# A change to a kernel

A Trainium2 kernel in raw Bass. Each change is traced through the code before it is run; then its result is given, and at the end why.

## The inputs

The reference program's inputs, by name, type and shape:

~~~text
L0_attn_x: float32 [1, 2048, 128]
L0_attn_Wq: float32 [128, 128]
L0_attn_Wk: float32 [128, 128]
L0_attn_Wv: float32 [128, 256]
L0_attn_Wg: float32 [128, 256]
L0_attn_Wgk1: float32 [128, 16]
L0_attn_Wgk2: float32 [16, 128]
L0_attn_bgk2: float32 [128]
L0_attn_Wo: float32 [256, 128]
L0_attn_g_norm_weight: float32 [64]
L0_ffn_Wr: float32 [128, 8]
L0_ffn_br: float32 [8]
L0_ffn_W1: float32 [8, 128, 512]
L0_ffn_b1: float32 [8, 512]
L0_ffn_W2: float32 [8, 512, 128]
L0_ffn_b2: float32 [8, 128]
~~~

## The kernel

This version passes the check below. Parts that the changes do not touch are left out, as marked.

~~~python
from contextlib import ExitStack
import concourse.bass as bass
from concourse import mybir
F32 = mybir.dt.float32
I32 = mybir.dt.int32
U32 = mybir.dt.uint32
ACT = mybir.ActivationFunctionType
ALU = mybir.AluOpType
AX_X = mybir.AxisListType.X
P = 128
HEADS = 4
EPS = 1e-5
GATE_NORMALIZER = 16.0
GROUP = 512
SAFE = 80.0
TOP = 2
AHEAD = 6
def build(nc, x, Wq, Wk, Wv, Wg, Wgk1, Wgk2, bgk2, Wo, g_norm, Wr, br, W1, b1, W2, b2, out):
    _, N, D = x.shape
    R = Wgk1.shape[1]
    DV = Wv.shape[1]
    E = Wr.shape[1]
    H = W1.shape[2]
    dk = P // HEADS
    dv = DV // HEADS
    T = N // P
    NG = N // GROUP
    TG = GROUP // P
    MID = P // 2 - 1
    HC = H // P
    DVC = DV // P
    NB = T // 2
    CAP = N + P
    ROW = D + 2
# ... lines 35 to 38 left out
    rows = nc.dram_tensor("expert_rows", [E * CAP, ROW], F32, kind="Internal").ap()
    results = nc.dram_tensor("expert_results", [TOP * N, D], F32, kind="Internal").ap()
    with ExitStack() as ctx:
        def sb(name, shape, dt=F32):
            return ctx.enter_context(nc.sbuf_tensor(name, shape, dt))
        def sem(name):
            return ctx.enter_context(nc.semaphore(name))
        x_sb = sb("x_sb", [P, T, D])
        wq_sb = sb("wq_sb", [P, P])
        wk_sb = sb("wk_sb", [P, P])
        wv_sb = sb("wv_sb", [P, DV])
        wg_sb = sb("wg_sb", [P, DV])
# ... lines 51 to 55 left out
        wr_sb = sb("wr_sb", [P, E])
        br_sb = sb("br_sb", [P, E])
# ... lines 58 to 60 left out
        b2_sb = sb("b2_sb", [P, E, D])
        ident = sb("ident", [P, P])
        causal = sb("causal", [P, P])
# ... lines 64 to 70 stand in the diff
        expert_row = sb("expert_row", [P, E])
# ... lines 72 to 74 left out
        xT = sb("xT", [P, N])
        wgk1T = sb("wgk1T", [R, P])
        wgk = sb("wgk", [P, P])
        wo_sb = sb("wo_sb", [P, DVC, D])
# ... lines 79 to 88 left out
        tile_decay = sb("tile_decay", [P, T])
        qm = sb("qm", [P, N])
        km = sb("km", [P, N])
        soft, zb = qm, km
# ... lines 93 to 109 stand in the diff
        lstd = sb("lstd", [P, 2, 1])
        rstd = sb("rstd", [P, 2, 1])
        x1T = sb("x1T", [P, 2, P])
        xr = sb("xr", [P, T, TOP, ROW])
        score = sb("score", [P, T, E])
# ... lines 115 to 118 left out
        hit = sb("hit", [P, T, E])
        so_far = sb("so_far", [P, T + 1, E])
# ... lines 121 to 123 left out
        place = sb("place", [P, T, E])
        placed = sb("placed", [P, T, TOP, E])
        slot_f = sb("slot_f", [P, T, TOP])
        slot = sb("slot", [P, T, TOP], U32)
        count = sb("count", [1, E])
# ... lines 129 to 139 left out
        xg = sb("xg", [P, AHEAD, ROW])
        w1_buf = [m[:, n * H:(n + 1) * H] for m in (km, qm) for n in range(AHEAD // 2)]
# ... lines 142 to 154 stand in the diff
        worst = sb("worst", [1, 1])
        wide_flag = sb("wide_flag", [1, 1], I32)
# ... lines 157 to 163 stand in the diff
        s_gatew = sem("gate_weights_loaded")
# ... lines 165 to 170 left out
        s_seed = sem("constants_zeroed")
        s_const = sem("constants_made")
        s_dinit = sem("vector_buffers_set")
        s_job = sem("projection_in_psum")
        s_jact = sem("act_emptied_bank")
# ... lines 176 to 193 left out
        s_flag = sem("range_flag_ready")
# ... lines 195 to 221 stand in the diff
        s_topat = sem("top_indices_found")
# ... lines 223 to 225 left out
        s_sofar = sem("running_hits_done")
# ... lines 227 to 230 left out
        s_weight = sem("weights_done")
        s_place0 = sem("places_taken")
        s_placed = sem("places_picked")
        s_slotf = sem("slots_as_float")
        s_slot = sem("slots_done")
        s_xcopy = sem("second_rows_copied")
        s_pad = sem("rows_padded")
        s_scat = sem("rows_scattered")
        s_tab = sem("table_step")
        s_table = sem("table_done")
        s_xg = [sem(f"rows_gathered{u}") for u in range(AHEAD)]
        s_w1 = [sem(f"w1_gathered{u}") for u in range(AHEAD)]
# ... lines 243 to 245 left out
        s_hb = sem("hidden_upper_in_psum")
# ... lines 247 to 253 left out
        s_ysum = [sem(f"results_loaded{g}") for g in range(NG)]
        s_acc0 = sem("first_result_added")
        s_acc = sem("second_result_added")
        s_fst = sem("final_stats")
# ... lines 258 to 263 stand in the diff
        jobs += [("wgk1T", 0, "dve"), ("wgk", 0, "dve")]
        jobs += [("z", g, "dve") for g in range(NG)]
        jobs += [("v", g, "dve") for g in range(NG)]
# ... lines 267 to 275 left out
        def bank_of(kind, g):
            return bank[at[kind, g] % 8]
        n_act = sum(j[2] == "act" for j in jobs)
# ... lines 279 to 281 left out
        def wide(ap, n):
# ... lines 283 to 298 stand in the diff
            for g in range(NG):
                sp.dma_start(x_sb[:, g * TG:(g + 1) * TG, :], x_tok[:, g * TG:(g + 1) * TG, :]).then_inc(s_x[g], 16)
            sp.dma_start(wv_sb[:, :], Wv).then_inc(s_vgw, 16)
# ... lines 302 to 306 left out
            for e in range(E):
                sp.dma_start(rows[e * CAP:(e + 1) * CAP, :].rearrange("(n p) c -> p n c", p=P),
                             pad_row[:, :].unsqueeze(1).to_broadcast([P, CAP // P, ROW])).then_inc(s_pad, 16)
            sp.dma_start(w2_sb[:, :, :].rearrange("p e (j d) -> p e j d", d=D),
# ... lines 311 to 328 stand in the diff
                sp.dma_start(ysum[:, g * TG:(g + 1) * TG, :],
                             results[g * GROUP * TOP:(g + 1) * GROUP * TOP, :].rearrange("(t p k) d -> p t (k d)", p=P, k=TOP)).then_inc(s_ysum[g], 16)
            for g in range(NG):
                sp.wait_ge(s_result, (g + 1) * TG)
                sp.dma_start(out_tok[:, g * TG:(g + 1) * TG, :], result[:, g * TG:(g + 1) * TG, :]).then_inc(s_stored, 16)
            sp.wait_ge(s_stored, 16 * NG)
        @block.gpsimd
        def _(pool):
# ... lines 337 to 350 stand in the diff
                                     base=0, pattern=[[1, P]], channel_multiplier=-1))
            const(pool.affine_select(out=before[:, :], in_=before[:, :], compare_op=ALU.is_ge, fill=0.0,
                                     base=-1, pattern=[[1, P]], channel_multiplier=-1))
            def count_up(ap, pattern, base, channel):
                const(pool.iota(ap, pattern=pattern, base=base, channel_multiplier=channel,
# ... lines 356 to 362 stand in the diff
            count_up(slot_id[:, :], [[1, SLOTS]], 0, 0)
            count_up(xr[:, :, :, ROW - 1], [[TOP * P, T], [1, TOP]], 0, TOP)
            for g in range(NG):
# ... lines 366 to 368 left out
                pool.wait_ge(s_jact, emptied(at["k", g])[1])
                pool.tensor_tensor(km[:, c], kT[:, c], ek[:, g % 2, :], ALU.mult).then_inc(s_km, 1)
# ... lines 371 to 405 stand in the diff
                    pool.wait_ge(s_out[u], (i // 3) * 16)
                pool.tensor_copy(dest[:, u:u + 1], xg[:, i % AHEAD, ROW - 1:ROW]).then_inc(s_dest, 1)
                pool.wait_ge(s_dest, i + 1)
                pool.wait_ge(s_yw, i + 1)
                pool.indirect_dma_start(out=results[:, :], in_=yw[:, u, :], in_offset=None,
                                        bounds_check=TOP * N - 1, oob_is_err=False,
                                        out_offset=bass.IndirectOffsetOnAxis(ap=dest[:, u:u + 1], axis=0)
# ... lines 413 to 418 stand in the diff
            act.dma_start(wgk2_sb[:, :], Wgk2).then_inc(s_gatew, 16)
# ... lines 420 to 455 left out
            for g in range(NG + 1):
# ... lines 457 to 460 left out
                if g < NG:
# ... lines 462 to 468 stand in the diff
            with act.If(too_wide):
                act.wait_ge(s_kc, NG)
                act.wait_ge(s_qc, NG)
# ... lines 472 to 487 stand in the diff
                act.activation(lstd[:, b, :], mv[:, b, 1:2], ACT.Ln, bias=eps_sb[:, :]).then_inc(s_lstd, 1)
                act.wait_ge(s_lstd, t + 1)
                if t >= 2:
                    act.wait_ge(s_x1, t - 1)
# ... lines 492 to 530 stand in the diff
                if not peeled or i >= 3:
                    act.wait_ge(s_hb, i - 2)
                act.activation(xgT[:, u, :], bank[7][:, 0:P], ACT.Copy).then_inc(s_gT, 1)
            def hidden_lower(i, u, peeled):
# ... lines 535 to 538 left out
                for j in range(HC // 2):
                    act.activation(hT[:, u, j, :], bank[2 * u][:, j * P:(j + 1) * P], ACT.Relu,
                                   bias=b1_sb[:, bass.ds(e * HC + j, 1)]).then_inc(s_hTa, 1)
# ... lines 542 to 547 left out
            for g in range(NG):
                t = slice(g * TG, (g + 1) * TG)
                act.wait_ge(s_fmv, (g + 1) * TG)
# ... lines 551 to 556 stand in the diff
            dve.memset(ones[:, :], 1.0).then_inc(s_dinit, 1)
# ... lines 558 to 564 stand in the diff
            for g in range(NG):
                dve.wait_ge(s_job, at["xT", g] + 1)
                dve.tensor_copy(xT[:, g * GROUP:(g + 1) * GROUP], bank_of("xT", g)).then_inc(s_jdve, 1)
# ... lines 568 to 580 left out
            def log_decays(g):
# ... lines 582 to 585 left out
                dve.wait_ge(s_jdve, emptied(at["z", g])[1])
# ... lines 587 to 593 stand in the diff
                if g >= 2:
                    dve.wait_ge(s_eq, 2 * (g - 1))
                dve.tensor_tensor(tiles(dist[:, g % 2, :]), cg, wide(cg[:, :, MID], P), ALU.subtract).then_inc(s_dist0, 1)
# ... lines 597 to 631 left out
            with dve.If(too_wide):
# ... lines 633 to 652 left out
                dve.memset(qm[:, :], 1.0 / dk).then_inc(s_turn, 1)
                dve.memset(km[:, :], 1.0).then_inc(s_turn, 1)
# ... lines 655 to 663 stand in the diff
                dve.bn_stats(stats[:, b, :], res[:, b, :]).then_inc(s_st, 1)
                dve.wait_ge(s_st, t + 1)
# ... lines 666 to 707 stand in the diff
                for t in (2 * b, 2 * b + 1):
                    dve.max(top8[:, t, :], score[:, t, :]).then_inc(s_top, 1)
# ... lines 710 to 726 left out
            def weigh(b):
                tt = slice(2 * b, 2 * b + 2)
                dve.wait_ge(s_egap, b + 1)
                dve.tensor_scalar(wsum[:, tt], egap[:, tt], 1.0, None, ALU.add).then_inc(s_wsum, 1)
                dve.wait_ge(s_wsum, b + 1)
# ... lines 732 to 740 stand in the diff
                dve.wait_ge(s_place0, b + 1)
                for k in range(TOP):
                    dve.tensor_tensor(placed[:, tt, k, :], hot[:, tt, k, :], place[:, tt, :], ALU.mult).then_inc(s_placed, 1)
                dve.wait_ge(s_placed, TOP * (b + 1))
                dve.tensor_reduce(slot_f[:, tt, :], placed[:, tt, :, :], AX_X, ALU.add).then_inc(s_slotf, 1)
# ... lines 746 to 784 stand in the diff
                ins.then_inc(s_tab, 1)
                dve.wait_ge(s_tab, step[0])
# ... lines 787 to 824 left out
            for i in range(SLOTS):
                if i + 1 < SLOTS:
                    es[i + 1] = hidden_upper(i + 1, (i + 1) % 3, True)
# ... lines 828 to 835 stand in the diff
                for n in range(g * TG, (g + 1) * TG):
                    dve.bn_stats(fstats[:, n, :], acc[:, n, :]).then_inc(s_fst, 1)
# ... lines 838 to 848 stand in the diff
            def job(kind, g):
                i = at[kind, g]
# ... lines 851 to 866 left out
                elif kind == "span":
                    pe.wait_ge(s_widest, 1)
                    last = nc.tensor.transpose(b[0:1, 0:P], widest[:, :], ident[:, :])
                elif kind == "wgk":
                    pe.wait_ge(*emptied(at["wgk1T", 0]))
                    last = mm(b[:, 0:P], wgk1T[:, :], wgk2_sb[:, :], start=True, stop=True)
                elif kind == "z":
                    pe.wait_ge(*emptied(at["xT", g]))
                    pe.wait_ge(*emptied(at["wgk", 0]))
                    last = mm(b[:, :], wgk[:, :], xT[:, c], start=True, stop=True)
                elif kind in ("q", "k"):
# ... lines 878 to 890 stand in the diff
            pe.wait_ge(s_jact, n_act)
# ... lines 892 to 894 left out
            with pe.If(too_wide):
                with pe.Fori(0, dv) as v:
                    turn = v * V_STEPS + 1
                    pe.wait_ge(s_turn, turn + 1)
                    for t in range(T):
                        last = mm(bank[t // TG][:, (t % TG) * P:(t % TG + 1) * P],
                                  v_col[:, t, :, :].rearrange("p h k -> p (h k)"), ident[:, :], start=True, stop=True)
# ... lines 902 to 908 stand in the diff
            def scores(t):
                g = t // TG
# ... lines 911 to 915 left out
                if t:
                    pe.wait_ge(s_aT, t)
                for h in range(HEADS):
# ... lines 919 to 1014 stand in the diff
                pe.wait_ge(s_xg[i % AHEAD], (i // AHEAD + 1) * 16)
# ... lines 1016 to 1071 left out
~~~

## The check

Each version is built for the chip and then run in the instruction-level simulator with its race detector on. The run must end, and the outputs must be finite and agree with the reference within bounds. A version can fail by a data race, a semaphore race, a deadlock, NaN or inf, wrong values, a read of memory that it has not written, or a refusal by the build. The simulator fills memory that was never written with NaN and refuses most reads of bytes that still belong to an earlier tile. The race detector takes semaphore waits and drains, with what follows from them, as order. Queue order serves between TensorE's matmuls and transposes, except in the row-tile case below; on another engine it does not order a compute instruction's write after an earlier compute instruction's read, whatever the distance. It also counts as data races, when nothing orders them, two engines on one PSUM bank and 32-partition quadrant, reads included; two matmuls from different row tiles of one tiling mode into one bank and quadrant; and two Pool instructions in which different Q7 cores both read or both write the same 16 partitions, the cores being counted from each operand's start partition. A wait on an engine's compute instruction covers its earlier compute instructions. Most reads of SBUF or PSUM bytes last written under another tensor's name are refused, padding included.

## Change 1, to the kernel above

~~~diff
--- before.py
+++ after.py
@@ -64,7 +64,8 @@
         keep = sb("keep", [P, P], I32)
         before = sb("before", [P, P])
         ones = sb("ones", [P, P])
-        head_mask = sb("head_mask", [P, HEADS, dv])
+        head_pick = sb("head_pick", [P, HEADS])
+        block_ones = sb("block_ones", [P, P])
         seg = sb("seg", [P, GROUP])
         eps_sb = sb("eps_sb", [P, 1])
         expert_id = sb("expert_id", [P, E])
@@ -93,17 +94,15 @@
         qc = sb("qc", [P, N])
         kc = sb("kc", [P, N])
         v_sb = sb("v_sb", [P, T, DV])
-        gate = sb("gate", [P, T, DV])
+        gate = sb("gate", [P, DVC, N])
         aT = sb("aT", [P, 2, HEADS, P])
         kcT = sb("kcT", [P, 2, P])
         state = sb("state", [P, 2, DV])
-        state_bd = sb("state_bd", [P, 2, HEADS, dv])
-        sq = sb("sq", [P, 2, DV])
-        ms = sb("ms", [P, 2, HEADS])
-        lrms = sb("lrms", [P, 2, HEADS])
-        rrms = sb("rrms", [P, 2, HEADS])
-        og = sb("og", [P, 2, DV])
-        oT = sb("oT", [P, 2, DVC, P])
+        sq = sb("sq", [P, 2, DVC, P])
+        lrms = sb("lrms", [P, DVC, P])
+        rrms = sb("rrms", [P, 2, DVC, P])
+        rgate = sb("rgate", [P, 2, DVC, P])
+        ogT = sb("ogT", [P, 2, DVC, P])
         res = sb("res", [P, 2, D])
         stats = sb("stats", [P, 2, 6])
         mv = sb("mv", [P, 2, 2])
@@ -142,13 +141,14 @@
         xgT, yb, yw = (kT[:, 3 * D * n:3 * D * (n + 1)].rearrange("p (u d) -> p u d", d=D) for n in range(3))
         hT = gT[:, 0:3 * H].rearrange("p (u j t) -> p u j t", j=HC, t=P)
         dest = sb("dest", [P, 3], U32)
-        ysum = gate[:, :, :]
+        ysum = gate[:, :, :].rearrange("p c n -> p (c n)").rearrange("p (t d) -> p t d", d=TOP * D)
         assert DV == TOP * D
         acc = xT[:, :].rearrange("p (t d) -> p t d", d=D)
         fstats = sb("fstats", [P, T, 6])
         fmv = sb("fmv", [P, T, 2])
         flog = sb("flog", [P, T])
         frstd = sb("frstd", [P, T])
+        fshift = sb("fshift", [P, T])
         result = x_sb
         span = sb("span", [P, 2, T])
         widest = sb("widest", [P, 1])
@@ -157,7 +157,6 @@
         decay, outer, states, q_states = qm, km, kc, kc
         v_col = xr[:, :, 0, 0:D].rearrange("p t (h k) -> p t h k", k=dk)
         v_heads = v_sb[:, :, :].rearrange("p t (h v) -> p t h v", v=dv)
-        head_pick = head_mask[:, :, 0]
         psum = ctx.enter_context(nc.psum_tensor("psum", [P, 8, 512], F32))
         bank = [psum[:, i, :] for i in range(8)]
         s_x = [sem(f"x_loaded{g}") for g in range(NG)]
@@ -195,27 +194,22 @@
         s_turn = sem("general_path_turn")
         s_a = sem("scores_in_psum")
         s_aT = sem("scores_masked")
-        s_kt = sem("kc_transposed")
+        s_act_bank = sem("act_bank_written")
+        s_dve_bank = sem("dve_bank_written")
         s_kcT = sem("kc_copied")
-        s_kv = sem("state_update_in_psum")
         s_state = sem("state_updated")
-        s_bd = sem("state_expanded")
         s_o = sem("o_in_psum")
         s_sq = sem("o_squared")
-        s_ms = sem("square_sum_done")
         s_lrms = sem("log_rms_done")
         s_rr = sem("rrms_done")
+        s_rg = sem("gate_over_rms_done")
         s_og = sem("o_gated")
-        s_ot = sem("o_transposed")
-        s_oT = sem("oT_copied")
-        s_y = sem("shared_bank_written")
         s_res = sem("residual_done")
         s_st = sem("stats_done")
         s_mv = sem("mean_var_done")
         s_lstd = sem("log_std_done")
         s_rstd = sem("rstd_done")
         s_x1 = sem("x1_done")
-        s_xt = sem("x1_transposed")
         s_x1T = sem("x1T_copied")
         s_score = sem("score_kept")
         s_top = sem("top8_found")
@@ -258,6 +252,7 @@
         s_fmv = sem("final_mean_var")
         s_flog = sem("final_log")
         s_frs = sem("final_rstd")
+        s_fshift = sem("final_shift")
         s_result = sem("result_done")
         s_stored = sem("stored")
         jobs = [("xT", g, "dve") for g in range(NG)]
@@ -283,16 +278,13 @@
             return ap.unsqueeze(2).to_broadcast([ap.shape[0], ap.shape[1], n])
         V_STEPS = 5 + 2 * NG
         V_END = 1 + dv * V_STEPS
-        AGE_RES, AGE_X1T, AGE_ROUTE, AGE_SCORE = 4, 5, 6, 7
-        ROUNDS = T + AGE_SCORE + 2
+        AGE_O, AGE_GATE, AGE_OUT, AGE_X1T, AGE_ROUTE, AGE_PLACE = 1, 2, 3, 4, 5, 6
+        ROUNDS = T + AGE_PLACE
+        def at_age(i, age):
+            return i - age if 0 <= i - age < T else None
         def batch_at(i, lag):
             t = i - lag
             return t // 2 if 0 <= t < T and t % 2 else None
-        def shared_write(i):
-            return (0 <= i - 3 < T or 0 <= i - AGE_ROUTE < T or batch_at(i, AGE_SCORE + 1) is not None
-                    or i == ROUNDS - 1)
-        def shared_upto(i):
-            return sum(shared_write(n) for n in range(i + 1))
         block = ctx.enter_context(nc.Block())
         @block.sync
         def _(sp):
@@ -311,18 +303,19 @@
                          W2.rearrange("e (j p) d -> p e j d", p=P)).then_inc(s_w2, 16)
             sp.dma_start(b2_sb[:, :, :], b2.partition_broadcast(P)).then_inc(s_w2, 16)
             sp.wait_ge(s_table, 1)
-            sp.wait_ge(s_scat, 16 * T * TOP)
             for i in range(SLOTS):
                 u = i % AHEAD
                 e = sp.value_load(table[0:1, 0, i:i + 1], min_val=0, max_val=E - 1)
                 r = sp.value_load(table[0:1, 1, i:i + 1], min_val=0, max_val=E * CAP - P)
                 if i >= AHEAD:
+                    sp.wait_ge(s_hb, i - AHEAD + 1)
+                sp.dma_start(w1_buf[u], W1[bass.ds(e, 1), :, :].rearrange("a p h -> p (a h)")).then_inc(s_w1[u], 16)
+                if i == 0:
+                    sp.wait_ge(s_scat, 16 * T * TOP)
+                if i >= AHEAD:
                     sp.wait_ge(s_yw, i - AHEAD + 1)
                     sp.wait_ge(s_dest, i - AHEAD + 1)
                 sp.dma_start(xg[:, u, :], rows[bass.ds(r, P), :]).then_inc(s_xg[u], 16)
-                if i >= AHEAD:
-                    sp.wait_ge(s_hb, i - AHEAD + 1)
-                sp.dma_start(w1_buf[u], W1[bass.ds(e, 1), :, :].rearrange("a p h -> p (a h)")).then_inc(s_w1[u], 16)
             for u in range(3):
                 sp.wait_ge(s_out[u], 16 * (SLOTS // 3))
             for g in range(NG):
@@ -337,14 +330,15 @@
             pool.memset(ident[:, :], 0.0).then_inc(s_seed, 1)
             pool.memset(causal[:, :], 1.0).then_inc(s_seed, 1)
             pool.memset(before[:, :], 1.0).then_inc(s_seed, 1)
-            pool.memset(head_mask[:, :, :], 0.0).then_inc(s_seed, 1)
+            pool.memset(head_pick[:, :], 0.0).then_inc(s_seed, 1)
+            pool.memset(block_ones[:, :], 0.0).then_inc(s_seed, 1)
             pool.memset(pad_row[:, :], 0.0).then_inc(s_seed, 1)
             n = [0]
             def const(ins):
                 n[0] += 1
                 ins.then_inc(s_const, 1)
                 pool.wait_ge(s_const, n[0])
-            pool.wait_ge(s_seed, 5)
+            pool.wait_ge(s_seed, 6)
             const(pool.affine_select(out=ident[:, :], in_=ident[:, :], compare_op=ALU.not_equal, fill=1.0,
                                      base=0, pattern=[[-1, P]], channel_multiplier=1))
             const(pool.affine_select(out=causal[:, :], in_=causal[:, :], compare_op=ALU.is_ge, fill=0.0,
@@ -356,7 +350,9 @@
                                 allow_small_or_imprecise_dtypes=True))
             count_up(pad_row[:, ROW - 1:ROW], [[1, 1]], TOP * N, 1)
             for h in range(HEADS):
-                const(pool.memset(head_mask[h * dk:(h + 1) * dk, h, :], 1.0))
+                const(pool.memset(head_pick[h * dk:(h + 1) * dk, h:h + 1], 1.0))
+            for c in range(P // dv):
+                const(pool.memset(block_ones[c * dv:(c + 1) * dv, c * dv:(c + 1) * dv], 1.0))
             count_up(expert_id[:, :], [[1, E]], 0, 0)
             count_up(expert_row[:, :], [[CAP, E]], 0, 0)
             count_up(full_tiles[:, :, :], [[0, E], [P, T]], 0, 0)
@@ -371,35 +367,32 @@
                 pool.wait_ge(s_km, g + 1)
                 pool.wait_ge(s_small, 3 * (g + 1))
                 pool.tensor_tensor(tiles(kc[:, c]), tiles(km[:, c]), wide(er[:, t], P), ALU.mult).then_inc(s_kc, 1)
-            def expand_state(t):
-                pool.wait_ge(s_state, t)
-                if t >= 3:
-                    pool.wait_ge(s_o, t - 2)
-                pool.tensor_tensor(state_bd[:, t % 2, :, :],
-                                   state[:, (t - 1) % 2, :].rearrange("p (h v) -> p h v", v=dv),
-                                   head_mask[:, :, :], ALU.mult).then_inc(s_bd, 1)
-            def copy_row(t):
-                pool.wait_ge(s_x1, t + 1)
-                pool.tensor_copy(xr[:, t, 1, 0:D], xr[:, t, 0, 0:D]).then_inc(s_xcopy, 1)
-            def scatter_rows(b):
-                pool.wait_ge(s_slot, b + 1)
-                pool.wait_ge(s_weight, b + 1)
-                pool.wait_ge(s_xcopy, 2 * (b + 1))
-                if b == 0:
-                    pool.wait_ge(s_pad, 16 * E)
-                for t in (2 * b, 2 * b + 1):
-                    for k in range(TOP):
-                        pool.indirect_dma_start(out=rows[:, :], in_=xr[:, t, k, :], in_offset=None,
-                                                out_offset=bass.IndirectOffsetOnAxis(ap=slot[:, t, k:k + 1], axis=0)
-                                                ).then_inc(s_scat, 16)
+            def gate_over_rms(t):
+                pool.wait_ge(s_rr, t + 1)
+                if t >= 2:
+                    pool.wait_ge(s_og, t - 1)
+                pool.tensor_tensor(rgate[:, t % 2, :, :], rrms[:, t % 2, :, :], gate[:, :, t * P:(t + 1) * P],
+                                   ALU.mult).then_inc(s_rg, 1)
+            def scatter_rows(t):
+                for k in range(TOP):
+                    pool.indirect_dma_start(out=rows[:, :], in_=xr[:, t, k, :], in_offset=None,
+                                            out_offset=bass.IndirectOffsetOnAxis(ap=slot[:, t, k:k + 1], axis=0)
+                                            ).then_inc(s_scat, 16)
+            pool.wait_ge(s_pad, 16 * E)
+            pool.wait_ge(s_jact, n_act)
             for i in range(ROUNDS + 1):
-                if 0 < i < T:
-                    expand_state(i)
-                if 0 <= i - AGE_RES < T:
-                    copy_row(i - AGE_RES)
-                b = batch_at(i, AGE_SCORE + 2)
+                t = at_age(i, AGE_GATE)
+                if t is not None:
+                    gate_over_rms(t)
+                b = batch_at(i, AGE_PLACE)
                 if b is not None:
-                    scatter_rows(b)
+                    pool.wait_ge(s_slot, b + 1)
+                    pool.wait_ge(s_weight, b + 1)
+                    pool.wait_ge(s_xcopy, 2 * (b + 1))
+                    scatter_rows(2 * b)
+                b = batch_at(i, AGE_PLACE + 1)
+                if b is not None:
+                    scatter_rows(2 * b + 1)
             def scatter_results(i, u, peeled):
                 pool.wait_ge(s_xg[i % AHEAD], (i // AHEAD + 1) * 16)
                 if not peeled or i >= 3:
@@ -413,6 +406,10 @@
                                         ).then_inc(s_out[u], 16)
             for i in range(SLOTS):
                 scatter_results(i, i % 3, True)
+            for g in range(NG):
+                t = slice(g * TG, (g + 1) * TG)
+                pool.wait_ge(s_ysum[g], 16)
+                pool.tensor_tensor(acc[:, t, :], ysum[:, t, 0:D], xr[:, t, 0, 0:D], ALU.add).then_inc(s_acc0, 1)
         @block.scalar
         def _(act):
             act.dma_start(wgk1_sb[:, :], Wgk1).then_inc(s_gatew, 16)
@@ -462,7 +459,7 @@
                     take_qk(g)
             for g in range(2 * NG):
                 act.wait_ge(s_job, at["g", g] + 1)
-                act.activation(gate[:, 2 * g:2 * g + 2, :], bank_of("g", g).rearrange("p (t v) -> p t v", v=DV),
+                act.activation(gate[:, g % DVC, g // DVC * GROUP:(g // DVC + 1) * GROUP], bank_of("g", g),
                                ACT.Silu).then_inc(s_jact, 1)
             act.wait_ge(s_flag, 1)
             too_wide = act.value_load(wide_flag[0:1, 0:1], min_val=0, max_val=1)
@@ -472,16 +469,22 @@
                 act.preload_act_table_set("natural_log_exp_and_others")
                 act.activation(decay[:, :], gT[:, :], ACT.Exp, scale=1 / GATE_NORMALIZER).then_inc(s_turn, 1)
             act.preload_act_table_set("natural_log_exp_and_others")
+            def inverse_rms(t):
+                act.activation(lrms[:, :, :], bank[6][:, 256:512].rearrange("p (c t) -> p c t", t=P), ACT.Ln,
+                               bias=eps_sb[:, :], scale=1.0 / dv).then_inc(s_lrms, 1)
+                act.wait_ge(s_lrms, t + 1)
+                if t >= 2:
+                    act.wait_ge(s_rg, t - 1)
+                act.activation(rrms[:, t % 2, :, :], lrms[:, :, :], ACT.Exp, scale=-0.5).then_inc(s_rr, 1)
+            def copy_kcT(t):
+                act.activation(kcT[:, t % 2, :], bank[6][:, 0:P], ACT.Copy).then_inc(s_kcT, 1)
             def copy_x1T(t):
-                act.wait_ge(s_xt, t + 1)
                 if t >= 2:
-                    act.wait_ge(s_y, shared_upto(t - 2 + AGE_ROUTE))
-                act.activation(x1T[:, t % 2, :], bank[7][:, 0:P], ACT.Copy).then_inc(s_x1T, 1)
-            def copy_kcT(t):
-                act.wait_ge(s_kt, t + 1)
-                if t >= 2:
-                    act.wait_ge(s_kv, t - 1)
-                act.activation(kcT[:, t % 2, :], bank[6][:, 0:P], ACT.Copy).then_inc(s_kcT, 1)
+                    act.wait_ge(s_dve_bank, t - 2 + AGE_ROUTE)
+                act.activation(x1T[:, t % 2, :], bank[6][:, P:2 * P], ACT.Copy).then_inc(s_x1T, 1)
+            def copy_row(t):
+                act.wait_ge(s_x1, t + 1)
+                act.activation(xr[:, t, 1, 0:D], xr[:, t, 0, 0:D], ACT.Copy).then_inc(s_xcopy, 1)
             def inverse_std(t):
                 b = t % 2
                 act.wait_ge(s_mv, t + 1)
@@ -492,39 +495,20 @@
                 act.activation(rstd[:, b, :], lstd[:, b, :], ACT.Exp, scale=-0.5).then_inc(s_rstd, 1)
             def square_o(t):
                 act.wait_ge(s_o, t + 1)
-                if t >= 2:
-                    act.wait_ge(s_ms, t - 1)
-                act.activation(sq[:, t % 2, :], bank[4 + t % 2][:, 0:DV], ACT.Square).then_inc(s_sq, 1)
-            def inverse_rms(t):
-                b = t % 2
-                act.wait_ge(s_ms, t + 1)
-                act.activation(lrms[:, b, :], ms[:, b, :], ACT.Ln, bias=eps_sb[:, :], scale=1.0 / dv).then_inc(s_lrms, 1)
-                act.wait_ge(s_lrms, t + 1)
-                if t >= 2:
-                    act.wait_ge(s_og, HEADS * (t - 1))
-                act.activation(rrms[:, b, :], lrms[:, b, :], ACT.Exp, scale=-0.5).then_inc(s_rr, 1)
-            def copy_oT(t):
-                act.wait_ge(s_ot, t + 1)
-                if t >= 2:
-                    act.wait_ge(s_y, shared_upto(t - 2 + 3))
-                act.activation(oT[:, t % 2, :, :], bank[6][:, 0:DV].rearrange("p (c t) -> p c t", t=P),
-                               ACT.Copy).then_inc(s_oT, 1)
+                act.activation(sq[:, t % 2, :, :], bank[4 + t % 2][:, 0:DV].rearrange("p (c t) -> p c t", t=P),
+                               ACT.Square).then_inc(s_sq, 1)
             for i in range(ROUNDS):
-                if 0 <= i - AGE_ROUTE < T:
-                    copy_x1T(i - AGE_ROUTE)
-                if i < T:
-                    copy_kcT(i)
-                if 0 <= i - AGE_RES < T:
-                    inverse_std(i - AGE_RES)
-                if 0 <= i - 1 < T:
-                    square_o(i - 1)
-                    inverse_rms(i - 1)
-                b = batch_at(i, AGE_SCORE)
+                b = batch_at(i, AGE_PLACE)
                 if b is not None:
                     act.wait_ge(s_gap, b + 1)
                     act.activation(egap[:, 2 * b:2 * b + 2], gap[:, 2 * b:2 * b + 2], ACT.Exp).then_inc(s_egap, 1)
-                if 0 <= i - 2 < T:
-                    copy_oT(i - 2)
+                if i <= T - 1 + AGE_X1T:
+                    act.wait_ge(s_act_bank, i + 1)
+                for age, stage in ((AGE_GATE, inverse_rms), (0, copy_kcT), (AGE_X1T, copy_x1T),
+                                   (AGE_OUT, inverse_std), (AGE_X1T, copy_row), (AGE_O, square_o)):
+                    t = at_age(i, age)
+                    if t is not None:
+                        stage(t)
             act.wait_ge(s_table, 1)
             def copy_rows(i, u, peeled):
                 act.wait_ge(s_gt, i + 1)
@@ -551,6 +535,11 @@
                 act.activation(flog[:, t], fmv[:, t, 1], ACT.Ln, bias=eps_sb[:, :]).then_inc(s_flog, 1)
                 act.wait_ge(s_flog, g + 1)
                 act.activation(frstd[:, t], flog[:, t], ACT.Exp, scale=-0.5).then_inc(s_frs, 1)
+                act.wait_ge(s_frs, g + 1)
+                act.wait_ge(s_fshift, g + 1)
+                for n in range(g * TG, (g + 1) * TG):
+                    act.activation(result[:, n, :], acc[:, n, :], ACT.Identity, bias=fshift[:, n:n + 1],
+                                   scale=frstd[:, n:n + 1]).then_inc(s_result, 1)
         @block.vector
         def _(dve):
             dve.memset(seg[:, :], 1.0).then_inc(s_dinit, 1)
@@ -558,7 +547,8 @@
             dve.memset(aT[:, :, :, :], 0.0).then_inc(s_dinit, 1)
             dve.memset(eps_sb[:, :], EPS).then_inc(s_dinit, 1)
             dve.memset(so_far[:, 0, :], 0.0).then_inc(s_dinit, 1)
-            dve.wait_ge(s_dinit, 5)
+            dve.memset(state[:, :, :], 0.0).then_inc(s_dinit, 1)
+            dve.wait_ge(s_dinit, 6)
             dve.memset(seg[:, 0::P], 0.0).then_inc(s_dinit, 1)
             dve.wait_ge(s_const, 2)
             dve.tensor_copy(keep[:, :], causal[:, :]).then_inc(s_dinit, 1)
@@ -587,7 +577,7 @@
                 dve.scalar_tensor_tensor(gT[:, c], zb[:, c], 0.0, soft[:, c], ALU.min, ALU.subtract).then_inc(s_g, 1)
                 dve.wait_ge(s_g, g + 1)
                 if g == 0:
-                    dve.wait_ge(s_dinit, 7)
+                    dve.wait_ge(s_dinit, 8)
                 dve.tensor_tensor_scan(cum[:, c], seg[:, :], gT[:, c], 0.0, ALU.mult, ALU.add).then_inc(s_cum, 1)
                 dve.wait_ge(s_cum, g + 1)
                 dve.tensor_tensor(rest[:, t], cg[:, :, P - 1], cg[:, :, MID], ALU.subtract).then_inc(s_rest, 1)
@@ -655,9 +645,30 @@
                 dve.memset(kc[:, :], 0.0).then_inc(s_turn, 1)
                 dve.tensor_copy(keep[:, :], ident[:, :]).then_inc(s_turn, 1)
                 dve.wait_ge(s_turn, V_END + 4)
+            def mask_scores(t):
+                dve.wait_ge(s_a, t + 1)
+                if t >= 2:
+                    dve.wait_ge(s_o, t - 1)
+                dve.copy_predicated(aT[:, t % 2, :, :], keep[:, :].unsqueeze(1).to_broadcast([P, HEADS, P]),
+                                    psum[:, 0:HEADS, 0:P]).then_inc(s_aT, 1)
             def residual(t):
-                b = t % 2
-                dve.tensor_tensor(res[:, b, :], bank[4 + (t + 1) % 2][:, 0:D], x_sb[:, t, :], ALU.add).then_inc(s_res, 1)
+                dve.tensor_tensor(res[:, t % 2, :], bank[7][:, 256:256 + D], x_sb[:, t, :], ALU.add).then_inc(s_res, 1)
+            def update_state(t):
+                if t >= 2:
+                    dve.wait_ge(s_o, t)
+                if t:
+                    dve.wait_ge(s_state, HEADS * t)
+                for h in range(HEADS):
+                    r = slice(h * dk, (h + 1) * dk)
+                    v = slice(h * dv, (h + 1) * dv)
+                    if t == 0:
+                        ins = dve.tensor_copy(state[r, 0, v], bank[7][r, v])
+                    else:
+                        ins = dve.scalar_tensor_tensor(state[r, t % 2, v], state[r, (t - 1) % 2, v], tile_decay[r, t:t + 1],
+                                                       bank[7][r, v], ALU.mult, ALU.add)
+                    ins.then_inc(s_state, 1)
+            def take_score(t):
+                dve.tensor_tensor(score[:, t, :], bank[7][:, 384:384 + E], br_sb[:, :], ALU.add).then_inc(s_score, 1)
             def mean_var(t):
                 b = t % 2
                 dve.wait_ge(s_res, t + 1)
@@ -666,42 +677,15 @@
                 if t >= 2:
                     dve.wait_ge(s_x1, t - 1)
                 dve.bn_aggr(mv[:, b, :], stats[:, b, :]).then_inc(s_mv, 1)
+            def gate_o(t):
+                dve.wait_ge(s_rg, t + 1)
+                dve.tensor_tensor(ogT[:, t % 2, :, :], bank[4 + t % 2][:, 0:DV].rearrange("p (c t) -> p c t", t=P),
+                                  rgate[:, t % 2, :, :], ALU.mult).then_inc(s_og, 1)
             def normalize(t):
                 b = t % 2
                 dve.wait_ge(s_rstd, t + 1)
                 dve.tensor_scalar(xr[:, t, 0, 0:D], res[:, b, :], mv[:, b, 0:1], rstd[:, b, :],
                                   ALU.subtract, ALU.mult).then_inc(s_x1, 1)
-            def mask_scores(t):
-                dve.wait_ge(s_a, t + 1)
-                if t >= 2:
-                    dve.wait_ge(s_o, t - 1)
-                dve.copy_predicated(aT[:, t % 2, :, :], keep[:, :].unsqueeze(1).to_broadcast([P, HEADS, P]),
-                                    psum[:, 0:HEADS, 0:P]).then_inc(s_aT, 1)
-            def update_state(t):
-                dve.wait_ge(s_kv, t + 1)
-                if t >= 2:
-                    dve.wait_ge(s_bd, t - 1)
-                if t == 0:
-                    dve.tensor_copy(state[:, 0, :], bank[7][:, 0:DV]).then_inc(s_state, 1)
-                else:
-                    dve.wait_ge(s_state, t)
-                    dve.scalar_tensor_tensor(state[:, t % 2, :], state[:, (t - 1) % 2, :], tile_decay[:, t:t + 1],
-                                             bank[7][:, 0:DV], ALU.mult, ALU.add).then_inc(s_state, 1)
-            def square_sum(t):
-                dve.wait_ge(s_sq, t + 1)
-                if t >= 2:
-                    dve.wait_ge(s_lrms, t - 1)
-                dve.tensor_reduce(ms[:, t % 2, :], sq[:, t % 2, :].rearrange("p (h v) -> p h v", v=dv), AX_X, ALU.add).then_inc(s_ms, 1)
-            def gate_o(t):
-                dve.wait_ge(s_rr, t + 1)
-                if t >= 2:
-                    dve.wait_ge(s_ot, t - 1)
-                for h in range(HEADS):
-                    v = slice(h * dv, (h + 1) * dv)
-                    dve.scalar_tensor_tensor(og[:, t % 2, v], bank[4 + t % 2][:, v], rrms[:, t % 2, h:h + 1],
-                                             gate[:, t, v], ALU.mult, ALU.mult).then_inc(s_og, 1)
-            def take_score(t):
-                dve.tensor_tensor(score[:, t, :], bank[4 + (t + AGE_ROUTE) % 2][:, P:P + E], br_sb[:, :], ALU.add).then_inc(s_score, 1)
             def choose(b):
                 tt = slice(2 * b, 2 * b + 2)
                 dve.wait_ge(s_score, 2 * b + 2)
@@ -732,9 +716,9 @@
                 dve.reciprocal(xr[:, tt, 0, D], wsum[:, tt]).then_inc(s_w1st, 1)
                 dve.wait_ge(s_w1st, b + 1)
                 dve.tensor_tensor(xr[:, tt, 1, D], egap[:, tt], xr[:, tt, 0, D], ALU.mult).then_inc(s_weight, 1)
-            def take_places(b, i):
+            def take_places(b):
                 tt = slice(2 * b, 2 * b + 2)
-                dve.tensor_tensor(place[:, tt, :], bank[4 + (i - 1) % 2][:, 256:256 + 2 * E].rearrange("p (t e) -> p t e", e=E),
+                dve.tensor_tensor(place[:, tt, :], bank[7][:, 400:400 + 2 * E].rearrange("p (t e) -> p t e", e=E),
                                   expert_row[:, :].unsqueeze(1).to_broadcast([P, 2, E]), ALU.add).then_inc(s_place0, 1)
             def find_slots(b):
                 tt = slice(2 * b, 2 * b + 2)
@@ -746,39 +730,31 @@
                 dve.wait_ge(s_slotf, b + 1)
                 dve.tensor_copy(slot[:, tt, :], slot_f[:, tt, :]).then_inc(s_slot, 1)
             dve.wait_ge(s_router, 32)
-            dve.wait_ge(s_const, 13)
-            for i in range(ROUNDS + 1):
-                if shared_write(i - 1):
-                    dve.wait_ge(s_y, shared_upto(i - 1))
-                    if 0 <= i - AGE_RES < T:
-                        residual(i - AGE_RES)
-                    if 0 <= i - AGE_SCORE < T:
-                        take_score(i - AGE_SCORE)
-                    b = batch_at(i, AGE_SCORE + 2)
-                    if b is not None:
-                        take_places(b, i)
-                    if i == ROUNDS:
-                        dve.tensor_copy(count[:, :], bank[4 + (i - 1) % 2][0:1, 320:320 + E]).then_inc(s_tab, 1)
-                if 0 <= i - AGE_RES < T:
-                    mean_var(i - AGE_RES)
+            dve.wait_ge(s_const, 15)
+            for i in range(ROUNDS):
                 if i < T:
                     mask_scores(i)
-                if 0 <= i - 1 < T:
-                    update_state(i - 1)
-                    square_sum(i - 1)
-                b = batch_at(i, AGE_SCORE)
+                if i:
+                    dve.wait_ge(s_dve_bank, i)
+                for age, stage in ((AGE_OUT, residual), (AGE_O, update_state), (AGE_ROUTE, take_score)):
+                    t = at_age(i, age)
+                    if t is not None:
+                        stage(t)
+                placing = batch_at(i, AGE_PLACE)
+                if placing is not None:
+                    take_places(placing)
+                if i == ROUNDS - 1:
+                    dve.tensor_copy(count[:, :], bank[7][0:1, 432:432 + E]).then_inc(s_tab, 1)
+                if placing is not None:
+                    weigh(placing)
+                    find_slots(placing)
+                for age, stage in ((AGE_OUT, mean_var), (AGE_GATE, gate_o), (AGE_OUT, normalize)):
+                    t = at_age(i, age)
+                    if t is not None:
+                        stage(t)
+                b = batch_at(i, AGE_ROUTE)
                 if b is not None:
                     choose(b)
-                if 0 <= i - AGE_RES < T:
-                    normalize(i - AGE_RES)
-                if 0 <= i - 1 < T:
-                    gate_o(i - 1)
-                b = batch_at(i, AGE_SCORE + 1)
-                if b is not None:
-                    weigh(b)
-                b = batch_at(i, AGE_SCORE + 2)
-                if b is not None:
-                    find_slots(b)
             step = [1]
             def chain(ins):
                 step[0] += 1
@@ -828,8 +804,6 @@
                 weighted(i, i % 3, es.pop(i), True)
             for g in range(NG):
                 t = slice(g * TG, (g + 1) * TG)
-                dve.wait_ge(s_ysum[g], 16)
-                dve.tensor_tensor(acc[:, t, :], ysum[:, t, 0:D], xr[:, t, 0, 0:D], ALU.add).then_inc(s_acc0, 1)
                 dve.wait_ge(s_acc0, g + 1)
                 dve.tensor_tensor(acc[:, t, :], acc[:, t, :], ysum[:, t, D:2 * D], ALU.add).then_inc(s_acc, 1)
                 dve.wait_ge(s_acc, g + 1)
@@ -838,11 +812,9 @@
                 for n in range(g * TG, (g + 1) * TG):
                     dve.wait_ge(s_fst, n + 1)
                     dve.bn_aggr(fmv[:, n, :], fstats[:, n, :]).then_inc(s_fmv, 1)
-            for g in range(NG):
+                dve.wait_ge(s_fmv, (g + 1) * TG)
                 dve.wait_ge(s_frs, g + 1)
-                for n in range(g * TG, (g + 1) * TG):
-                    dve.tensor_scalar(result[:, n, :], acc[:, n, :], fmv[:, n, 0:1], frstd[:, n:n + 1],
-                                      ALU.subtract, ALU.mult).then_inc(s_result, 1)
+                dve.scalar_tensor_tensor(fshift[:, t], fmv[:, t, 0], -1.0, frstd[:, t], ALU.mult, ALU.mult).then_inc(s_fshift, 1)
         @block.tensor
         def _(pe):
             mm = nc.tensor.matmul
@@ -878,13 +850,15 @@
                     if g == 0:
                         pe.wait_ge(s_projw, 32)
                     last = mm(b[:, :], (wq_sb if kind == "q" else wk_sb)[:, :], xT[:, c], start=True, stop=True)
-                else:
+                elif kind == "v":
                     if g == 0:
                         pe.wait_ge(s_vgw, 32)
-                    w = wv_sb if kind == "v" else wg_sb
                     for u in range(2):
                         t = 2 * g + u
-                        last = mm(b[:, u * DV:(u + 1) * DV], xT[:, t * P:(t + 1) * P], w[:, :], start=True, stop=True)
+                        last = mm(b[:, u * DV:(u + 1) * DV], xT[:, t * P:(t + 1) * P], wv_sb[:, :], start=True, stop=True)
+                else:
+                    m, n = g % DVC, g // DVC
+                    last = mm(b[:, :], wg_sb[:, m * P:(m + 1) * P], xT[:, n * GROUP:(n + 1) * GROUP], start=True, stop=True)
                 last.then_inc(s_job, 1)
             for kind, g, _ in jobs:
                 job(kind, g)
@@ -902,7 +876,7 @@
                     last.then_inc(s_turn, 1)
                     pe.wait_ge(s_turn, turn + 3 + 2 * NG)
                     for t in range(T):
-                        last = mm(bank[4][:, t * HEADS:(t + 1) * HEADS], q_states[:, t * P:(t + 1) * P], head_pick,
+                        last = mm(bank[4][:, t * HEADS:(t + 1) * HEADS], q_states[:, t * P:(t + 1) * P], head_pick[:, :],
                                   start=True, stop=True)
                     last.then_inc(s_turn, 1)
                 pe.wait_ge(s_turn, V_END + 4)
@@ -919,96 +893,87 @@
                     r = slice(h * dk, (h + 1) * dk)
                     last = mm(bank[h][:, 0:P], km[r, c], qm[r, c], start=True, stop=True)
                 last.then_inc(s_a, 1)
+            def act_bank_read(i):
+                for s, age in ((s_kcT, 0), (s_lrms, AGE_GATE), (s_x1T, AGE_X1T)):
+                    t = at_age(i, age)
+                    if t is not None:
+                        pe.wait_ge(s, t + 1)
+            def dve_bank_read(i):
+                for s, age, steps in ((s_state, AGE_O, HEADS), (s_res, AGE_OUT, 1), (s_score, AGE_ROUTE, 1)):
+                    t = at_age(i, age)
+                    if t is not None:
+                        pe.wait_ge(s, steps * (t + 1))
+                b = batch_at(i, AGE_PLACE)
+                if b is not None:
+                    pe.wait_ge(s_place0, b + 1)
             def transpose_kc(t):
+                return nc.tensor.transpose(bank[6][:, 0:P], kc[:, t * P:(t + 1) * P], ident[:, :])
+            def sum_squares(t):
+                pe.wait_ge(s_sq, t + 1)
+                return mm(bank[6][:, 256:512], block_ones[:, :], sq[:, t % 2, :, :].rearrange("p c t -> p (c t)"),
+                          start=True, stop=True)
+            def transpose_x1(t):
+                pe.wait_ge(s_x1, t + 1)
+                return nc.tensor.transpose(bank[6][:, P:2 * P], xr[:, t, 0, 0:D], ident[:, :])
+            def update(t):
+                pe.wait_ge(s_kcT, t + 1)
+                return mm(bank[7][:, 0:DV], kcT[:, t % 2, :], v_sb[:, t, :], start=True, stop=True)
+            def project_out(t):
+                pe.wait_ge(s_og, t + 1)
+                for c in range(DVC):
+                    last = mm(bank[7][:, 256:256 + D], ogT[:, t % 2, c, :], wo_sb[:, c, :], start=(c == 0), stop=(c == DVC - 1))
+                return last
+            def route(t):
+                pe.wait_ge(s_x1T, t + 1)
+                return mm(bank[7][:, 384:384 + E], x1T[:, t % 2, :], wr_sb[:, :], start=True, stop=True)
+            def rank(b):
+                pe.wait_ge(s_sofar, 2 * b + 2)
+                mm(bank[7][:, 400:400 + 2 * E], before[:, :], hit[:, 2 * b:2 * b + 2, :].rearrange("p t e -> p (t e)"),
+                   start=True, stop=False)
+                return mm(bank[7][:, 400:400 + 2 * E], ones[:, :], so_far[:, 2 * b:2 * b + 2, :].rearrange("p t e -> p (t e)"),
+                          start=False, stop=True)
+            def attend(t):
+                b = bank[4 + t % 2]
+                pe.wait_ge(s_aT, t + 1)
+                if t >= 2:
+                    pe.wait_ge(s_og, t - 1)
                 if t:
-                    pe.wait_ge(s_kcT, t)
-                if t >= 3:
-                    pe.wait_ge(s_oT, t - 2)
-                nc.tensor.transpose(bank[6][:, 0:P], kc[:, t * P:(t + 1) * P], ident[:, :]).then_inc(s_kt, 1)
-            def update(t, i):
-                pe.wait_ge(s_kcT, t + 1)
-                if 0 <= i - 1 - AGE_X1T < T:
-                    pe.wait_ge(s_x1T, i - AGE_X1T)
-                if t:
-                    pe.wait_ge(s_state, t)
-                mm(bank[7][:, 0:DV], kcT[:, t % 2, :], v_sb[:, t, :], start=True, stop=True).then_inc(s_kv, 1)
-            def shared_read(i):
-                if 0 <= i - 3 < T:
-                    pe.wait_ge(s_res, i - 3 + 1)
-                if 0 <= i - AGE_ROUTE < T:
-                    pe.wait_ge(s_score, i - AGE_ROUTE + 1)
-                n = batch_at(i, AGE_SCORE + 1)
-                if n is not None:
-                    pe.wait_ge(s_place0, n + 1)
-            def attend(t, i):
-                b = bank[4 + t % 2]
-                if t >= 2:
-                    pe.wait_ge(s_og, HEADS * (t - 1))
-                shared_read(i - 1)
-                if t:
-                    pe.wait_ge(s_bd, t)
-                    mm(b[:, 0:DV], qc[:, t * P:(t + 1) * P], state_bd[:, t % 2, :, :].rearrange("p h v -> p (h v)"),
-                       start=True, stop=True, skip_group_check=True)
-                pe.wait_ge(s_aT, t + 1)
+                    pe.wait_ge(s_state, HEADS * t)
+                    for c in range(DVC):
+                        mm(b[:, c * P:(c + 1) * P], state[:, (t - 1) % 2, c * P:(c + 1) * P], qc[:, t * P:(t + 1) * P],
+                           start=(c == 0), stop=True, skip_group_check=True)
                 for h in range(HEADS):
-                    last = mm(b[:, h * dv:(h + 1) * dv], aT[:, t % 2, h, :], v_sb[:, t, h * dv:(h + 1) * dv],
-                              start=(t == 0 and h == 0), stop=True, skip_group_check=True)
+                    c, r = h // DVC, (h % DVC) * dv
+                    last = mm(b[r:r + dv, c * P:(c + 1) * P], v_sb[:, t, h * dv:(h + 1) * dv], aT[:, t % 2, h, :],
+                              start=(t == 0 and c == 0), stop=True, skip_group_check=True)
                 last.then_inc(s_o, 1)
-            def transpose_o(t):
-                pe.wait_ge(s_og, HEADS * (t + 1))
-                pe.wait_ge(s_kcT, min(t + 3, T))
-                if t + 2 >= T:
-                    pe.wait_ge(s_oT, t)
-                for c in range(DVC):
-                    last = nc.tensor.transpose(bank[6][:, c * P:(c + 1) * P], og[:, t % 2, c * P:(c + 1) * P], ident[:, :])
-                last.then_inc(s_ot, 1)
-            def project_out(t, b):
-                pe.wait_ge(s_oT, t + 1)
-                for c in range(DVC):
-                    last = mm(b[:, 0:D], oT[:, t % 2, c, :], wo_sb[:, c, :], start=(c == 0), stop=(c == DVC - 1))
-                return last
-            def route(t, b):
-                pe.wait_ge(s_x1T, t + 1)
-                return mm(b[:, P:P + E], x1T[:, t % 2, :], wr_sb[:, :], start=True, stop=True)
-            def rank(n, b):
-                pe.wait_ge(s_sofar, 2 * n + 2)
-                mm(b[:, 256:256 + 2 * E], before[:, :], hit[:, 2 * n:2 * n + 2, :].rearrange("p t e -> p (t e)"),
-                   start=True, stop=False)
-                return mm(b[:, 256:256 + 2 * E], ones[:, :], so_far[:, 2 * n:2 * n + 2, :].rearrange("p t e -> p (t e)"),
-                          start=False, stop=True)
-            def transpose_x1(t, i):
-                pe.wait_ge(s_x1, t + 1)
-                if i - 1 < T:
-                    pe.wait_ge(s_state, i)
-                if t:
-                    pe.wait_ge(s_x1T, t)
-                nc.tensor.transpose(bank[7][:, 0:P], xr[:, t, 0, 0:D], ident[:, :]).then_inc(s_xt, 1)
             pe.wait_ge(s_wo2, 1)
             pe.wait_ge(s_router, 32)
             for i in range(ROUNDS):
                 if i < T:
                     scores(i)
-                    transpose_kc(i)
-                if 0 <= i - 1 < T:
-                    update(i - 1, i)
-                    attend(i - 1, i)
-                if 0 <= i - 2 < T:
-                    transpose_o(i - 2)
-                if shared_write(i):
-                    b = bank[4 + i % 2]
-                    shared_read(i - 2)
-                    if 0 <= i - 3 < T:
-                        last = project_out(i - 3, b)
-                    if 0 <= i - AGE_ROUTE < T:
-                        last = route(i - AGE_ROUTE, b)
-                    n = batch_at(i, AGE_SCORE + 1)
-                    if n is not None:
-                        last = rank(n, b)
+                if i <= T - 1 + AGE_X1T:
+                    if i:
+                        act_bank_read(i - 1)
+                    for age, stage in ((0, transpose_kc), (AGE_GATE, sum_squares), (AGE_X1T, transpose_x1)):
+                        t = at_age(i, age)
+                        if t is not None:
+                            last = stage(t)
+                    last.then_inc(s_act_bank, 1)
+                if i:
+                    dve_bank_read(i - 1)
+                    for age, stage in ((AGE_O, update), (AGE_OUT, project_out), (AGE_ROUTE, route)):
+                        t = at_age(i, age)
+                        if t is not None:
+                            last = stage(t)
+                    b = batch_at(i, AGE_PLACE)
+                    if b is not None:
+                        last = rank(b)
                     if i == ROUNDS - 1:
-                        last = mm(b[:, 320:320 + E], ones[:, :], so_far[:, T, :], start=True, stop=True)
-                    last.then_inc(s_y, 1)
-                if 0 <= i - AGE_X1T < T:
-                    transpose_x1(i - AGE_X1T, i)
+                        last = mm(bank[7][:, 432:432 + E], ones[:, :], so_far[:, T, :], start=True, stop=True)
+                    last.then_inc(s_dve_bank, 1)
+                if at_age(i, AGE_O) is not None:
+                    attend(i - AGE_O)
             pe.wait_ge(s_table, 1)
             pe.wait_ge(s_w2, 32)
             def transpose_rows(i, u, peeled):
~~~

### Trace

1. The hunks in order:
- Buffers: `head_mask` becomes `head_pick` and `block_ones`. `gate` becomes [P, DVC, N]. `state_bd`, `ms`, `og`, `oT` go. `rgate`, `ogT` and `fshift` come, `lrms` (one slot) and `rrms` change shape, and `ysum` is a new view of `gate`.
- Semaphores: `s_act_bank`, `s_dve_bank`, `s_rg` and `s_fshift` replace several. AGE constants are new.
- SP: the W1 load moves ahead of the `s_scat` wait.
- Pool: seed count 6, new constants, `gate_over_rms`, scatters, first result add.
- ACT: transposed gate, `inverse_rms` from bank 6, `copy_row`, `square_o`, final Identity.
- DVE: state memset, dinit 6 and 8, stages reading bank 7, `s_const` 15, `fshift`.
- PE: "g" jobs, bank 6 for ACT, bank 7 for DVE, `attend` with output transposed.

2. Constant counts. Pool seeds are ident, causal, before, head_pick, block_ones, pad_row: 6. With DV = 2·D, D = 128 and dv = 64, the consts are 3 selects, pad iota, 4 head memsets, 2 block memsets, expert_id, expert_row, full_tiles, slot_id and the xr iota: 15, as waited. The old total was 13. pad_row's iota keeps position 4. The dinit order is five memsets, state as sixth, seg edges 7, keep 8, matching `wait_ge(s_dinit, 8)`. PE reads `block_ones` after `s_sq`, which follows `s_o`, `s_aT` and DVE's wait for 15. Start partitions 0/32/64/96 are legal for the head memsets' 32 partitions, and 0/64 for the block memsets' 64.

3. Gate jobs. Did "g" lose its weight wait? The `s_vgw` 32 wait stays in job v 0, listed before the g jobs on the same PE queue. Job g writes [128, 512] for m = g%2, n = g//2; ACT stores it to `gate[:, g % DVC, g // DVC * GROUP:...]`. Pool waits `s_jact, n_act` first. `ysum` has 2N/256 = T rows of 256, the same bytes of the same tensor.

4. Bank 6. PE round i waits `act_bank_read(i-1)`, then writes columns 0:128 (kc), 256:512 (squares), 128:256 (x1), one increment. Round 0 gives 1, round T+3 gives T+4; ACT waits i+1 over that same range. Round 5 reads squares(3), kc(5), x1(1), all written in PE round 5. Each start clears bits, not data, and no group remains open.

5. Bank 7. PE increments once per round from i=1, so DVE's wait for i matches. Columns: 0:256 update, 256:384 projection, 384 scores, 400 places, 432 count. These stay apart if E ≤ 16. The last round T+5 has rank for t = T-1 plus count; no later PE write reaches bank 7 before `s_table`. `dve_bank_read` waits HEADS·(t+1) state increments, residual, score and place of the previous round, so no PE write meets a DVE read.

6. `attend`. For t ≥ 1, c=0 has start over 128 partitions and clears the bank's bits; c=1 overwrites where bits are clear. Heads then add to partitions 0:64 or 64:128. For t=0, h=0 starts in quadrants 0 and 1, h=1 in quadrants 2 and 3; h=2 and h=3 find clear bits and overwrite, as the Trainium skill's page "PSUM — Partial Sum Buffer" states for bank × quadrant. All contractions have K=128, hence no differing row tiles. `v_sb` as lhsT gives [v, token], matching gate's layout. The state product needs zero off-diagonal blocks: both slots are memset and only `state[r, ·, v]` blocks are written.

7. State reuse. `update_state(t)` overwrites slot t%2, read by attend(t-1); `wait_ge(s_o, t)` covers it. Its own reads wait HEADS·t. For t=1, slot 1 has had only its memset, waited at dinit 6. attend(t) waits HEADS·t, meaning state t-1.

8. Is single-slot `lrms` overwritten by Ln(t) while Exp(t-1) reads it? The `s_lrms` wait names only Ln. Ln(t) follows `s_act_bank` t+3, whose PE round waited on `s_sq` t+1. square_o(t) was issued in ACT round t+1, after Exp(t-1), and a wait on it covers earlier ACT instructions. At t = T-1 the same stage still exists in round T+1. Ordered.

9. Other double buffers.
- `rrms` waits `s_rg` t-1; `rgate` waits `s_og` t-1.
- `ogT` slot t%2 was read in PE round t+1, and DVE has waited for t+2.
- `sq` slot: ACT has waited on PE round t+1, after sum_squares(t-2).
- `kcT`: update(t-2) was in PE round t-1, before act-bank round t.
- `x1T`: the wait for t+3 covers route(t-2).
- `res`: DVE round t+3 follows PE transpose_x1(t-1), which waited `s_x1` ≥ t, so normalize(t-2) is finished.
- Banks 4/5: attend(t) waits `s_og` t-1; that gate followed the squaring through `s_sq`, `s_rr`, `s_rg`, so ACT and DVE reads are ordered too.

10. Deadlock, middle round i. PE's act part needs square_o(i-2) from ACT round i-1 and x1(i-4) from DVE round i-1. ACT then makes rrms(i-2), Pool rgate, DVE `gate_o(i-2)`. DVE's earlier `weigh` needs egap, which ACT issues at the head of round i from the previous round's `choose`. ACT's `inverse_std(i-3)` needs `mean_var`, after `weigh` and needing no later ACT work. PE projection(i-3) needs gate_o of round i-1. Pool issues rgate before waiting `s_slot`. At i = T+5 ACT still gives the last egap, and Pool's loop reaches T+6 for tile T-1's scatters. No cycle.

11. SP. The early W1 load overwrites km/qm after `s_table`, which follows the count, hence all scores. Row gathers stay behind the `s_scat` wait at i=0. Later W1 loads wait `s_hb` i-5, whose inputs were loaded in an earlier trip.

12. Tail. Pool's acc add waits `s_ysum`; DVE waits `s_acc0`, which carries that order. ACT gives `s_frs`, DVE multiplies -mean·rstd into `fshift`, ACT then applies scale·acc + bias: the same normalization. `s_result` rises TG per group. Pool operands are all SBUF.

13. Arithmetic. `block_ones` sums 64 partitions per head and broadcasts; scale 1/dv follows. wo_sb's [P, DVC, D] layout matches ogT. Growth is about 0.6 KiB. The g_norm folding and the inside of `choose` are in omitted lines; nothing printed changes them.

14. Riskiest is the single `lrms`, closed by `pe.wait_ge(s_sq, t + 1)` in `sum_squares` together with ACT's `s_act_bank` wait. Nothing traced fails; the forecast is a pass.

Verdict before the run: it passes the check (chance of passing: 86 in 100).

### Result

The version passed the check.

## Why change 1 passed

A near version failed with a data race:

~~~text
RaceCondition: Single-core race (core 0)
READ(x1T) without proper synchronization with prior op WRITE(x1T) which is Activation instruction #190, but this READ is only synchronized with Activation instructions through #187.
Prior Instruction I-2234 : ACT Activation wait:S[dve_bank_written]>=18 out=[dt.float32@x1T_set+128:[[256, 128], [1, 128]]] in=[dt.float32@psum_set+3200:[[4096, 128], [1, 128]], 0, 1, 0] func=ActivationFunctionType.Copy  update:S[x1T_copied]++1
[cut]
~~~

From that version to this one:

~~~diff
--- before.py
+++ after.py
@@ -917,4 +917,5 @@
                 return nc.tensor.transpose(bank[6][:, P:2 * P], xr[:, t, 0, 0:D], ident[:, :])
             def update(t):
+                pe.wait_ge(s_kcT, t + 1)
                 return mm(bank[7][:, 0:DV], kcT[:, t % 2, :], v_sb[:, t, :], start=True, stop=True)
             def project_out(t):
@@ -924,4 +925,5 @@
                 return last
             def route(t):
+                pe.wait_ge(s_x1T, t + 1)
                 return mm(bank[7][:, 384:384 + E], x1T[:, t % 2, :], wr_sb[:, :], start=True, stop=True)
             def rank(b):
~~~

The easiest break is in the last trips of the pipeline. In most rounds PE already waits for `x1T` through `act_bank_read(i - 1)`, before `route` runs. That call stands under `if i <= T - 1 + AGE_X1T`, so its last trip is round T+3. `route(T - 1)` runs in round T+4, where nothing but its own `pe.wait_ge(s_x1T, t + 1)` orders it after ACT's copy.

The near version lacks this line, and the message fits that trip. The write waits for `dve_bank_written` 18, and `t - 2 + AGE_ROUTE` is t+3, so t = 15. Column 128 of `x1T` is slot 1. PSUM offset 3200 is 6·512 + 128, bank 6 from column P. Tile 15 being the last means T = 16.

The read is synchronized only through #187, likely the `rstd` Exp of tile 15, reached through `s_x1`. The copy is #190. The read is likely `route(15)`, which the message does not name.

The rule comes from the check and the message: a read on one engine must be ordered after another engine's write by a wait that covers it. Waiting for bank 7 readers does not cover this ACT write. The near version on a chip was not run.

The trace in hindsight. The forecast was right. No one step decided it; steps 4 to 12 closed the risks they named, but the sharpest edge was missed. Step 9 closed `x1T` only as a write after a read ("covers route(t-2)") and never asked who orders `route`'s read after the copy, at T+4 above all. Step 14 named `lrms` instead.

Step 13 is false: "Growth is about 0.6 KiB". With T = 16, D = 128 and dv = 64, 7760 bytes come and 7264 go, so growth is 496 bytes, about 0.48 KiB.

Step 3's "listed before the g jobs" rests on left-out lines. The pass settles for the simulator that the gate weights, the job order and the left-out insides of `choose` hold on this run.

To carry over. When a pipeline gets one shared wait per round under an `if` that ends early, list each consumer that runs in the rounds after that end. Check that each has a wait on the producer of its operand, either its own, as `route(T - 1)` has here, or an earlier one on the same engine that covers it.
